# Stacked cross attention: grouped and masked layers alternating, split float32 matmuls

A Trainium2 kernel in raw Bass, and a series of changes to it. Each change is traced through the code, then its result is given.

A prologue projects the context into keys and values, splits the grouped layers' keys, values, and query and output weights into high and low parts, and parks all of these in internal DRAM tensors. Eight iterations (two layer pairs times four batches) then run four phases each: phases 0 and 1 score the two 512-token blocks of a grouped layer, and phases 2 and 3 those of a masked layer. `sync` issues the loads, `tensor` multiplies into PSUM, `scalar` makes high parts and exponentials and stores results, `vector` makes low parts, maxima, sums and residual adds, and `gpsimd` scales the probabilities. The engines are ordered by counted semaphores, whose targets are written from `it`, the phase number `k = 4 * it + ph` and the step `u`. Each block of `X` is loaded from `xs[it]`, updated twice and stored to `xs[it + BATCH]`.

## The inputs

The reference program's inputs, by name, type and shape:

~~~text
x: float32 [4, 1024, 512]
ctx_2048: float32 [4, 64, 1024]
mask_S_fk1: float32 [1024]
mask_S_fk0: float32 [1024]
L0_xattn_wq: float32 [512, 512]
L0_xattn_wk: float32 [1024, 128]
L0_xattn_wv: float32 [1024, 128]
L0_xattn_wo: float32 [512, 512]
L0_xattn_norm_w: float32 [512]
L1_xattn_Wq: float32 [512, 1024]
L1_xattn_Wk: float32 [1024, 1024]
L1_xattn_Wv: float32 [1024, 1024]
L1_xattn_Wo: float32 [1024, 512]
L1_xattn_bo: float32 [512]
L1_xattn_token_indices_A: int32 [2]
L1_xattn_token_indices_B: int32 [2]
L2_xattn_wq: float32 [512, 512]
L2_xattn_wk: float32 [1024, 128]
L2_xattn_wv: float32 [1024, 128]
L2_xattn_wo: float32 [512, 512]
L2_xattn_norm_w: float32 [512]
L3_xattn_Wq: float32 [512, 1024]
L3_xattn_Wk: float32 [1024, 1024]
L3_xattn_Wv: float32 [1024, 1024]
L3_xattn_Wo: float32 [1024, 512]
L3_xattn_bo: float32 [512]
L3_xattn_token_indices_A: int32 [2]
L3_xattn_token_indices_B: int32 [2]
~~~

## The kernel

This version passes the check below.

~~~python
from contextlib import ExitStack
import numpy as np
import concourse.bass as bass
from concourse import mybir
F32 = mybir.dt.float32
F32R = mybir.dt.float32r
I32 = mybir.dt.int32
ALU = mybir.AluOpType
ACT = mybir.ActivationFunctionType
AX_X = mybir.AxisListType.X
P = 128
BATCH = 4
TOKENS = 1024
D = 512
DC = D // P
KEYS = 64
CTX = 1024
CC = CTX // P
HEADS = 16
KVH = 4
HD_G = D // HEADS
HK = HEADS * KEYS
KC = HK // P
BLK = 512
NBLK = TOKENS // BLK
TT = BLK // P
HALF = 512
HH = HALF // KEYS
STEPS = 8
PAIRS = 2
ITS = PAIRS * BATCH
G_SCALE = float(np.float32(1.0) / np.sqrt(np.float32(HD_G)))
M_SCALE = 0.125
SUPPRESS = 20.0
EPS = 1e-5
AUX = TT * NBLK * KEYS + DC
def bass_cross_attention_stack(nc, xT, ctxT, wkvM, wkvG, wqG, woG, wqM, woM, normw, bo, masks, idx, xs):
    ctx = ExitStack()
    with ctx:
        def sb(name, shape, dt=F32):
            return ctx.enter_context(nc.sbuf_tensor(name, shape, dt))
        def sem(name):
            return ctx.enter_context(nc.semaphore(name))
        sKVM = nc.dram_tensor("s_kvm", (8, BATCH, P, 4 * P), F32, kind="Internal").ap()
        sKVMh = sKVM.rearrange("(a h) b p n -> a h b p n", h=2)
        sKG = nc.dram_tensor("s_kg", (PAIRS, BATCH, P, 2, HK), F32, kind="Internal").ap()
        sVG = nc.dram_tensor("s_vg", (PAIRS, BATCH, P, 2, HK), F32, kind="Internal").ap()
        sWG = nc.dram_tensor("s_wg", (PAIRS, 2, P, 2, DC * D), F32, kind="Internal").ap()
        sAux = nc.dram_tensor("s_aux", (PAIRS, P, AUX), F32, kind="Internal").ap()
        foldM = sb("foldM", [P, 2, DC, HK], F32R)
        foldN = sb("foldN", [P, 2, KC, D], F32R)
        qT = foldM[:, :, 0:2, :].rearrange("p s a (b n) -> p s (a b) n", n=BLK)
        kG = foldM[:, :, 2, :]
        oT = foldN[:, :, 0:2, :]
        X = [sb(f"x{b}", [P, DC, BLK]) for b in range(NBLK)]
        xhl = sb("xhl", [P, 2, DC, BLK], F32R)
        xqhl = sb("xqhl", [P, 2, 2, BLK], F32R)
        xsq = sb("xsq", [P, 2, BLK])
        prob = [sb(f"prob{b}", [P, TT, HK]) for b in range(2)]
        pT = sb("pT", [P, 2, 2, BLK], F32R)
        vG = sb("vG", [P, 2, KC, P], F32R)
        wq = sb("wq", [P, 2, DC, D], F32R)
        wo = sb("wo", [P, 2, DC, D], F32R)
        ring = sb("ring", [P, 4, BLK])
        kv = sb("kv", [P, 2, 4 * P])
        aux = sb("aux", [P, AUX])
        ident = sb("ident", [P, P])
        small = sb("small", [P, 64])
        tiny = sb("tiny", [P, 8])
        ssum = small[:, 0:4]
        inv = [small[:, 4:8], small[:, 8:12]]
        mhalf = small[:, 12:16]
        hmax = [small[:, 16:24], small[:, 56:64]]
        hsum = [small[:, 24:32], tiny[:, 0:8]]
        rsum = [small[:, 32:40], small[:, 40:48]]
        gscale = small[:, 49:53]
        ones = small[:, 48:49]
        bias = aux[:, 0:TT * NBLK * KEYS].rearrange("p (t k) -> p t k", k=KEYS)
        bout = aux[:, TT * NBLK * KEYS:AUX]
        def bank(name):
            return ctx.enter_context(nc.psum_tensor(name, [P, 512], F32))
        OB = [bank(f"OB{c}") for c in range(4)]
        TB = bank("TB")
        MX = bank("MX")
        SB = [bank(f"SB{i}") for i in range(2)]
        PB = [TB, MX, SB[0], SB[1]]
        names = ("ctx_in repeated kvp kv_evac g_done g_hi g_stage wsp_in wsp_scaled wsp_hi wsp wsp_st "
                 "c_in c_made c_f c_eq c_m1 c_m2 c_sel c_scale bias_a aux_ok aux_st xcopy zero idented "
                 "ld_wq ld_vg ld_wo ld_kg ld_x0 ld_x1 ld_aux ld_kv stored0 stored1 "
                 "scores biased maxed evac exped hsummed summed normed trans pt_hi pt_lo mixed ot_hi ot_lo "
                 "outd xnew xb_hi xb_lo qchunk qd q_hi q_lo x_hi x_lo x_sq rmsd meand powd invd "
                 "fold fold_hi fold_lo").split()
        S = {n: sem("s_" + n) for n in names}
        w0_in = [sem(f"s_w0_in{i}") for i in range(2)]
        wg_in = [sem(f"s_wg_in{i}") for i in range(2)]
        kv_st = [sem(f"s_kv_st{i}") for i in range(4)]
        g_st = [sem(f"s_g_st{i}") for i in range(4)]
        ld_ring = [sem(f"s_ld_ring{i}") for i in range(4)]
        block = ctx.enter_context(nc.Block())
        cx = prob[0][:, 0:2, :].rearrange("p a (b n) -> p (a b) n", n=BATCH * KEYS)
        w0 = prob[0][:, 2:4, :].rearrange("p a n -> p (a n)").rearrange("p (s c m) -> p s c m", s=2, c=CC)
        stM = prob[1][:, 0:2, :].rearrange("p a (s b m) -> p (a s) b m", s=2, b=BATCH)
        rep = prob[1][:, 2:4, :].rearrange("p a n -> p (a n)").rearrange("p (s c m) -> p s c m", s=2, c=CC)
        wG = X[0][:, :, :].rearrange("p a n -> p (a n)").rearrange("p (s c m) -> p s c m", s=2, c=CC)
        flatM = foldM[:, :, :, :].rearrange("p s c n -> p (s c n)")
        stK = [flatM[:, i * 2048:(i + 1) * 2048].rearrange("p (s b n) -> p s b n", s=2, b=BATCH) for i in range(2)]
        stV = [flatM[:, i * 2048:(i + 1) * 2048].rearrange("p (s t n) -> p s t n", s=2, t=KC) for i in range(2, 4)]
        stW = [foldN[:, :, 4 * i:4 * i + 4, :] for i in range(2)]
        def diagonals(n, bank, part):
            if n < 4:
                return [(stK[n % 2][32 * r:32 * r + 32, part, :, KEYS * r:KEYS * (r + 1)],
                         bank[32 * r:32 * r + 32, 0:BATCH * KEYS].rearrange("p (b k) -> p b k", k=KEYS))
                        for r in range(4)]
            pieces = []
            for a in range(2):
                for odd in range(2):
                    rows, col = slice(64 * a, 64 * a + 64), HD_G * (2 * odd + a)
                    pieces.append((stV[n % 2][rows, part, odd::2, col:col + HD_G],
                                   bank[rows, 0:P].rearrange("p (g d) -> p g d", d=HD_G)))
            return pieces
        def fold_part(ph, t, part):
            if ph == 2:
                return (PB[t % 4][:, :].rearrange("p (c m) -> p c m", c=DC), foldM[:, part, :, t * P:(t + 1) * P])
            return PB[t % 4][:, :], foldN[:, part, t, :]
        @block.sync
        def _(sp):
            sp.dma_start(cx, ctxT).then_inc(S["ctx_in"], 16)
            for j in range(2):
                sp.dma_start(w0[:, j], wkvM[j]).then_inc(w0_in[j], 16)
            sp.dma_start(small[:, 56:60].bitcast(I32), idx[0].partition_broadcast(P)).then_inc(S["c_in"], 16)
            sp.dma_start(small[:, 60:64].bitcast(I32), idx[1].partition_broadcast(P)).then_inc(S["c_in"], 16)
            sp.dma_start(xsq[:, 0, 0:16], masks).then_inc(S["c_in"], 16)
            sp.dma_start(xsq[:, 0, 16:24], normw).then_inc(S["c_in"], 16)
            sp.dma_start(xsq[:, 0, 24:32], bo).then_inc(S["c_in"], 16)
            sp.dma_start(xs[0:BATCH], xT).then_inc(S["xcopy"], 16)
            def kv_weights(n, j):
                sp.wait_ge(S["kvp"], n - 1)
                sp.dma_start(w0[:, j % 2], wkvM[n]).then_inc(w0_in[j % 2], 16)
            kv_weights(2, 0)
            kv_weights(3, 3)
            with sp.Fori(1, 8) as g:
                for j in range(4):
                    kv_weights(4 * g + j, j)
            for n in range(4):
                if n >= 2:
                    sp.wait_ge(S["g_done"], 4 * (n - 1))
                sp.dma_start(wG[:, n % 2], wkvG[n // 2, n % 2]).then_inc(wg_in[n % 2], 16)
            for n in range(4):
                if n >= 1:
                    sp.wait_ge(S["wsp"], n)
                sp.dma_start(X[1][:, :, :], (wqG if n % 2 == 0 else woG)[n // 2]).then_inc(S["wsp_in"], 16)
            def body(it, first):
                if first:
                    lp, b, it2 = 0, 0, 0
                    value = lambda factor, plus=0: factor * it + plus
                else:
                    known = {}
                    def value(factor, plus=0):
                        if (factor, plus) not in known:
                            known[factor, plus] = sp.snap(factor * it + plus)
                        return known[factor, plus]
                    lp, b = sp.snap(it // BATCH), (it - BATCH * (it // BATCH)).with_bounds(min_val=0, max_val=BATCH - 1)
                    for factor, plus in ([(16, -16), (32, -23), (16, 0), (16, -8), (32, 0)] + [(16, n - 3) for n in range(4)]
                                         + [(8, n) for n in range(1, 9)] + [(16, n) for n in range(1, 13)]):
                        value(factor, plus)
                if first:
                    sp.wait_ge(S["wsp_st"], 4 * 16)
                    for i in range(4):
                        sp.wait_ge(g_st[i], 4 * 16)
                        sp.wait_ge(kv_st[i], 8 * 16)
                    sp.wait_ge(S["aux_st"], 2 * 16)
                    sp.wait_ge(S["xcopy"], 16)
                else:
                    sp.wait_ge(S["stored0"], value(16, -16))
                    sp.wait_ge(S["stored1"], value(16, -16))
                    sp.wait_ge(S["scores"], value(32, -23))
                sp.dma_start(wq[:, :, :, :].bitcast(F32).rearrange("p s c n -> p s (c n)"), sWG[lp, 0]
                             ).then_inc(S["ld_wq"], 16)
                def ring_load(n, src):
                    if n < 4:
                        if not first:
                            sp.wait_ge(S["fold"], value(16, n - 3))
                    elif n < 12:
                        sp.wait_ge(S["x_lo"], value(8, n - 3))
                        sp.wait_ge(S["x_sq"], value(8, n - 3))
                    else:
                        sp.wait_ge(S["fold"], value(16, n - 11))
                    sp.dma_start(ring[:, n % 4], src).then_inc(ld_ring[n % 4], 16)
                for c in range(DC):
                    ring_load(c, xs[it, 0, :, c, :])
                if not first:
                    sp.wait_ge(S["outd"], value(16, -8))
                sp.dma_start(vG[:, :, :, :].bitcast(F32).rearrange("p s t m -> p s (t m)"), sVG.rearrange("l b p s n -> (l b) p s n")[it]
                             ).then_inc(S["ld_vg"], 16)
                sp.dma_start(wo[:, :, :, :].bitcast(F32).rearrange("p s c n -> p s (c n)"), sWG[lp, 1]
                             ).then_inc(S["ld_wo"], 16)
                if not first:
                    sp.wait_ge(S["scores"], value(32))
                sp.dma_start(kG.bitcast(F32), sKG.rearrange("l b p s n -> (l b) p s n")[it]).then_inc(S["ld_kg"], 16)
                for c in range(DC):
                    ring_load(4 + c, xs[it, 1, :, c, :])
                if not first:
                    sp.wait_ge(S["stored0"], value(16))
                sp.dma_start(X[0][:, :, :], xs[it, 0]).then_inc(S["ld_x0"], 16)
                if not first:
                    sp.wait_ge(S["fold"], value(16))
                sp.dma_start(kv[:, :, :], sKVMh[lp * 2, :, b].rearrange("h p n -> p h n")).then_inc(S["ld_kv"], 16)
                for t in range(4):
                    ring_load(8 + t, wqM[lp, t])
                if not first:
                    sp.wait_ge(S["xnew"], value(16))
                sp.dma_start(aux[:, :], sAux[lp]).then_inc(S["ld_aux"], 16)
                if not first:
                    sp.wait_ge(S["stored1"], value(16))
                sp.dma_start(X[1][:, :, :], xs[it, 1]).then_inc(S["ld_x1"], 16)
                for t in range(4, KC):
                    ring_load(8 + t, wqM[lp, t])
                sp.wait_ge(S["fold"], value(16, 8))
                sp.dma_start(kv[:, :, :], sKVMh[lp * 2 + 1, :, b].rearrange("h p n -> p h n")).then_inc(S["ld_kv"], 16)
                for t in range(KC):
                    ring_load(16 + t, woM[lp, t])
            body(0, True)
            with sp.Fori(1, ITS) as it:
                body(it, False)
            sp.wait_ge(S["stored0"], 16 * ITS)
            sp.wait_ge(S["stored1"], 16 * ITS)
        @block.tensor
        def _(pe):
            def three(out, a_hi, a_lo, b_hi, b_lo, start, stop):
                pe.matmul(out, a_hi, b_hi, start=start, stop=False)
                pe.matmul(out, a_hi, b_lo, start=False, stop=False)
                return pe.matmul(out, a_lo, b_hi, start=False, stop=stop)
            pe.wait_ge(S["ctx_in"], 16)
            def kv_job(half, j):
                pe.wait_ge(w0_in[j % 2], 16 * (half + 1))
                for c in range(CC):
                    last = pe.matmul(OB[j][:, 0:BATCH * KEYS], w0[:, j % 2, c, :], cx[:, c, :],
                                     start=(c == 0), stop=(c == CC - 1))
                last.then_inc(S["kvp"], 1)
            for j in range(4):
                kv_job(j // 2, j)
            with pe.Fori(1, 8) as g:
                for j in range(4):
                    pe.wait_ge(S["kv_evac"], 4 * g + j - 3)
                    kv_job(2 * g + j // 2, j)
            for lp in range(PAIRS):
                for n in range(8):
                    i = 8 * lp + n
                    pe.wait_ge(S["repeated"], i + 1)
                    if n == 4:
                        pe.wait_ge(wg_in[1], 16 * (lp + 1))
                    if i >= 4:
                        pe.wait_ge(S["g_stage"], i - 3)
                    else:
                        pe.wait_ge(S["kv_evac"], 32)
                    for c in range(CC):
                        lhsT = rep[:, i % 2, c, :]
                        rhs = cx[:, c, :] if n < 4 else wG[:, 1, c, :]
                        out = OB[i % 4][:, 0:BATCH * KEYS if n < 4 else P]
                        last = pe.matmul(out, lhsT, rhs, start=(c == 0), stop=(c == CC - 1))
                    last.then_inc(S["g_done"], 1)
            pe.wait_ge(S["idented"], 4)
            pe.wait_ge(S["g_stage"], 16)
            def q_bound(it, ph, first):
                k = 4 * it + ph
                a = 2 * it + ph
                pe.wait_ge(S["ld_wq"], 16 * (it + 1))
                for c in range(DC):
                    pe.wait_ge(S["x_lo"], 4 * a + c + 1)
                    for j in range(4):
                        if c == 0 and not (first and ph == 0):
                            if j == 0 and not (first and ph == 1):
                                pe.wait_ge(S["pt_lo"], 8 * (k - 1))
                            elif j == 0:
                                pe.wait_ge(S["q_lo"], 1)
                            elif j == 1 and ph == 0:
                                pe.wait_ge(S["fold_lo"], 16 * it)
                            elif j == 1:
                                pe.wait_ge(S["q_lo"], 4 * a)
                            else:
                                pe.wait_ge(S["evac"], 8 * k + j - 3)
                        last = three(PB[j][:, :], wq[:, 0, c, j * P:(j + 1) * P], wq[:, 1, c, j * P:(j + 1) * P],
                                     xqhl[:, 0, c % 2, :], xqhl[:, 1, c % 2, :], c == 0, c == DC - 1)
                        if c == DC - 1:
                            last.then_inc(S["qd"], 1)
                    pe.wait_ge(S["x_sq"], 4 * a + c + 1)
                    if c == 0 and not first:
                        pe.wait_ge(S["xnew"], 4 * (k - 1))
                    elif c == 0 and ph == 1:
                        pe.wait_ge(S["rmsd"], 1)
                    for tt in range(TT):
                        last = pe.matmul(OB[3][:, tt * DC + c:tt * DC + c + 1], xsq[:, c % 2, tt * P:(tt + 1) * P],
                                         ones, start=True, stop=True)
                    last.then_inc(S["qchunk"], 1)
            def fold_bound(it, ph):
                k = 4 * it + ph
                pe.wait_ge(S["ld_kv"], 16 * (2 * it + ph - 1))
                for t in range(KC):
                    i = 8 * (ph - 2) + t
                    pe.wait_ge(ld_ring[t % 4], 16 * (6 * it + 2 + i // 4 + 1))
                    if t >= 4:
                        pe.wait_ge(S["fold_lo"], 16 * it + i - 3)
                    elif t == 0:
                        pe.wait_ge(S["pt_lo"], 8 * (k - 1))
                    elif t == 1:
                        pe.wait_ge(S["ot_lo"], 4 * (2 * it + ph - 1))
                    else:
                        pe.wait_ge(S["evac"], 8 * k + t - 3)
                    blk = kv[:, t // 4, (t % 4) * P:(t % 4 + 1) * P]
                    if ph == 2:
                        for c in range(DC):
                            last = pe.matmul(PB[t % 4][:, c * P:(c + 1) * P], ring[:, t % 4, c * P:(c + 1) * P], blk,
                                             start=True, stop=True)
                    else:
                        last = pe.matmul(PB[t % 4][:, :], blk, ring[:, t % 4, :], start=True, stop=True)
                    last.then_inc(S["fold"], 1)
            def transposes(it, ph, t, tail=False):
                k = 4 * it + ph
                pr = prob[(ph - 1) % 2]
                pe.wait_ge(S["normed"], 8 * (k - 1) + 4 * (t // 4) + 4)
                if t > 0 or tail:
                    pe.wait_ge(S["pt_lo"], 8 * (k - 1) + t)
                elif ph < 2:
                    pe.wait_ge(S["q_lo"], 4 * (2 * it + ph) + 1)
                else:
                    pe.wait_ge(S["fold_lo"], 16 * it + 8 * (ph - 2) + 5)
                for tt in range(TT):
                    last = pe.transpose(TB[:, tt * P:(tt + 1) * P], pr[:, tt, t * P:(t + 1) * P], ident[:, :])
                last.then_inc(S["trans"], 1)
            def open_out(it, ph, c, first, tail=False):
                k = 4 * it + ph
                if not (first and ph == 1):
                    pe.wait_ge(S["xnew"], 4 * (k - 2) + c + 1)
                if c == 3 and ph < 2 and not tail:
                    pe.wait_ge(S["rmsd"], 2 * it + ph + 1)
            def product(it, ph, t, first, tail=False):
                k = 4 * it + ph
                pe.wait_ge(S["pt_lo"], 8 * (k - 1) + t + 1)
                if ph in (0, 3):
                    if ph == 3:
                        pe.wait_ge(S["fold_lo"], 16 * it + 8 + t + 1)
                    for c in range(DC):
                        if t == 0:
                            open_out(it, ph, c, first, tail)
                        last = three(OB[c][:, :], foldN[:, 0, t, c * P:(c + 1) * P], foldN[:, 1, t, c * P:(c + 1) * P],
                                     pT[:, t % 2, 0, :], pT[:, t % 2, 1, :], t == 0, t == KC - 1)
                        if t == KC - 1:
                            last.then_inc(S["outd"], 1)
                    return
                a = 2 * it + ph - 1
                if t == 0:
                    pe.wait_ge(S["ld_vg"], 16 * (it + 1))
                if t % 2 == 0:
                    if t > 0:
                        pe.wait_ge(S["ot_lo"], 4 * a + t // 2)
                    elif ph == 1:
                        pe.wait_ge(S["q_lo"], 4 * (a + 1) + 2)
                    else:
                        pe.wait_ge(S["fold_lo"], 16 * it + 6)
                last = three(MX[:, :], vG[:, 0, t, :], vG[:, 1, t, :], pT[:, t % 2, 0, :], pT[:, t % 2, 1, :],
                             t % 2 == 0, t % 2 == 1)
                if t % 2 == 1:
                    last.then_inc(S["mixed"], 1)
            def out_part(it, ph, j, part, first):
                a = 2 * it + ph - 1
                pe.wait_ge(S["ot_lo"], 4 * a + j + 1)
                if j == 0:
                    pe.wait_ge(S["ld_wo"], 16 * (it + 1))
                for c in (2 * part, 2 * part + 1):
                    if j == 0:
                        open_out(it, ph, c, first)
                    last = three(OB[c][:, :], wo[:, 0, j, c * P:(c + 1) * P], wo[:, 1, j, c * P:(c + 1) * P],
                                 oT[:, 0, j % 2, :], oT[:, 1, j % 2, :], j == 0, j == 3)
                    if j == 3:
                        last.then_inc(S["outd"], 1)
            def scores(it, ph, u):
                k = 4 * it + ph
                hf, tt = u // 4, u % 4
                if u >= 2:
                    pe.wait_ge(S["evac"], 8 * k + u - 1)
                out = SB[u % 2]
                tok = slice(tt * P, (tt + 1) * P)
                if ph < 2:
                    a = 2 * it + ph
                    if u == 0:
                        pe.wait_ge(S["q_lo"], 4 * a + 3)
                        pe.wait_ge(S["ld_kg"], 16 * (it + 1))
                    if u == 1:
                        pe.wait_ge(S["q_lo"], 4 * a + 4)
                    for i in range(2):
                        j = 2 * hf + i
                        last = three(out[:, i * 256:(i + 1) * 256], qT[:, 0, j, tok], qT[:, 1, j, tok],
                                     kG[:, 0, j * 256:(j + 1) * 256], kG[:, 1, j * 256:(j + 1) * 256], True, True)
                else:
                    if u == 0:
                        pe.wait_ge(S["fold_lo"], 16 * it + 8 * (ph - 2) + 7)
                    if u == 1:
                        pe.wait_ge(S["fold_lo"], 16 * it + 8 * (ph - 2) + 8)
                    for c in range(DC):
                        if u == 0:
                            pe.wait_ge(S["xb_hi"], 4 * (2 * it + ph - 2) + c + 1)
                            pe.wait_ge(S["xb_lo"], 4 * (2 * it + ph - 2) + c + 1)
                        last = three(out[:, :], xhl[:, 0, c, tok], xhl[:, 1, c, tok],
                                     foldM[:, 0, c, hf * HALF:(hf + 1) * HALF], foldM[:, 1, c, hf * HALF:(hf + 1) * HALF],
                                     c == 0, c == DC - 1)
                last.then_inc(S["scores"], 1)
            def phase(it, ph, first, tail=False):
                out_of = not (first and ph == 0)
                grouped = ph in (1, 2)
                for u in range(STEPS):
                    if out_of:
                        transposes(it, ph, u, tail)
                        if u > 0:
                            product(it, ph, u - 1, first, tail)
                        if grouped and u >= 3:
                            out_part(it, ph, (u - 3) // 2, (u - 3) % 2, first)
                    if not tail:
                        scores(it, ph, u)
                if out_of:
                    product(it, ph, KC - 1, first, tail)
                    if grouped:
                        out_part(it, ph, 2, 1, first)
                        out_part(it, ph, 3, 0, first)
                        out_part(it, ph, 3, 1, first)
            def body(it, first):
                for ph in range(4):
                    if ph < 2:
                        q_bound(it, ph, first)
                    else:
                        fold_bound(it, ph)
                    phase(it, ph, first)
            body(0, True)
            with pe.Fori(1, ITS) as it:
                body(it, False)
            phase(ITS, 0, False, tail=True)
        @block.scalar
        def _(act):
            def kv_store(g, j, first):
                act.wait_ge(S["kv_evac"], 4 * g + j + 1)
                act.dma_start(sKVM[g].rearrange("b p n -> p b n")[:, :, j * P:(j + 1) * P], stM[:, j]
                              ).then_inc(kv_st[j], 16)
            for j in range(4):
                kv_store(0, j, True)
            with act.Fori(1, 8) as g:
                for j in range(4):
                    kv_store(g, j, False)
            act.wait_ge(S["zero"], 2)
            for lp in range(PAIRS):
                for n in range(8):
                    i = 8 * lp + n
                    act.wait_ge(S["g_done"], i + 1)
                    s = n % 2 + 2 * (n // 4)
                    if i >= 8 or n % 4 >= 2:
                        act.wait_ge(g_st[s], 16 * (2 * lp + (n % 4) // 2))
                    for dst, src in diagonals(n, OB[i % 4], 0):
                        last = act.activation(dst, src, ACT.Copy)
                    last.then_inc(S["g_hi"], 1)
                    act.wait_ge(S["g_stage"], i + 1)
                    if n < 4:
                        act.dma_start(sKG[lp].rearrange("b p s n -> p s b n")[:, :, :, n * 256:(n + 1) * 256],
                                      stK[n % 2].bitcast(F32)).then_inc(g_st[s], 16)
                    else:
                        act.dma_start(sVG[lp, n - 4], stV[n % 2].bitcast(F32).rearrange("p s t m -> p s (t m)")
                                      ).then_inc(g_st[s], 16)
            for n in range(4):
                act.wait_ge(S["wsp_scaled"], n + 1)
                if n >= 2:
                    act.wait_ge(S["wsp_st"], 16 * n)
                for c in range(DC):
                    last = act.activation(stW[n % 2][:, 0, c, :], X[1][:, c, :], ACT.Copy)
                last.then_inc(S["wsp_hi"], 1)
                act.wait_ge(S["wsp"], n + 1)
                act.dma_start(sWG[n // 2, n % 2], stW[n % 2].bitcast(F32).rearrange("p s c n -> p s (c n)")
                              ).then_inc(S["wsp_st"], 16)
            def body(it, first):
                for ph in range(4):
                    k = 4 * it + ph
                    if ph < 2:
                        a = 2 * it + ph
                        for c in range(DC):
                            act.wait_ge(ld_ring[c], 16 * (6 * it + ph + 1))
                            if not (first and ph == 0 and c < 2):
                                act.wait_ge(S["qchunk"], 4 * a + c - 1)
                            act.activation(xqhl[:, 0, c % 2, :], ring[:, c, :], ACT.Copy).then_inc(S["x_hi"], 1)
                            act.activation(xsq[:, c % 2, :], ring[:, c, :], ACT.Square).then_inc(S["x_sq"], 1)
                        for j in range(4):
                            act.wait_ge(S["qd"], 4 * a + j + 1)
                            act.activation(qT[:, 0, j, :], PB[j][:, :], ACT.Copy).then_inc(S["q_hi"], 1)
                    else:
                        for t in range(KC):
                            act.wait_ge(S["fold"], 16 * it + 8 * (ph - 2) + t + 1)
                            src, dst = fold_part(ph, t, 0)
                            act.activation(dst, src, ACT.Copy).then_inc(S["fold_hi"], 1)
                    out_of = not (first and ph == 0)
                    grouped = ph in (1, 2)
                    for u in range(STEPS):
                        if out_of:
                            pt_hi(k, u)
                        if grouped and u >= 2 and u % 2 == 0:
                            ot_hi(2 * it + ph - 1, u // 2 - 1)
                        if u == 1 and ph == 0 and not first:
                            store(it - 1, 0)
                        if u == 1 and ph == 1 and not first:
                            store(it - 1, 1)
                        act.wait_ge(S["evac"], 8 * k + u + 1)
                        own = prob[ph % 2][:, u % 4, (u // 4) * HALF:(u // 4 + 1) * HALF]
                        if ph < 2:
                            if u == 0:
                                act.wait_ge(S["invd"], 2 * it + ph + 1)
                            act.activation(own, own, ACT.Exp, scale=inv[ph][:, u % 4:u % 4 + 1]).then_inc(S["exped"], 1)
                        else:
                            act.activation(own, own, ACT.Exp).then_inc(S["exped"], 1)
                    if grouped:
                        ot_hi(2 * it + ph - 1, 3)
                        for c in range(DC):
                            act.wait_ge(S["xnew"], 4 * (k - 1) + c + 1)
                            act.activation(xhl[:, 0, c, :], X[ph - 1][:, c, :], ACT.Copy).then_inc(S["xb_hi"], 1)
            def pt_hi(k, t):
                act.wait_ge(S["trans"], 8 * (k - 1) + t + 1)
                act.activation(pT[:, t % 2, 0, :], TB[:, :], ACT.Copy).then_inc(S["pt_hi"], 1)
            def ot_hi(a, j):
                act.wait_ge(S["mixed"], 4 * a + j + 1)
                act.activation(oT[:, 0, j % 2, :], MX[:, :], ACT.Copy).then_inc(S["ot_hi"], 1)
            def store(it, blk):
                act.wait_ge(S["xnew"], 16 * it + 4 * (3 + blk))
                act.dma_start(xs[it + BATCH, blk], X[blk][:, :, :]).then_inc(S[f"stored{blk}"], 16)
            body(0, True)
            with act.Fori(1, ITS) as it:
                body(it, False)
            store(ITS - 1, 0)
            for t in range(KC):
                pt_hi(4 * ITS, t)
            store(ITS - 1, 1)
        @block.vector
        def _(dve):
            def lo_part(out, psum, hi):
                return dve.tensor_tensor(out, psum, hi.bitcast(F32), ALU.subtract)
            dve.memset(stM, 0.0).then_inc(S["zero"], 1)
            dve.memset(flatM.bitcast(F32), 0.0).then_inc(S["zero"], 1)
            dve.memset(small[:, 12:16], -0.5).then_inc(S["idented"], 1)
            dve.memset(gscale, G_SCALE).then_inc(S["idented"], 1)
            dve.memset(ones, 1.0).then_inc(S["idented"], 1)
            dve.wait_ge(S["zero"], 2)
            def kv_stage(g, j, first):
                dve.wait_ge(S["kvp"], 4 * g + j + 1)
                if not first:
                    dve.wait_ge(kv_st[j], 16 * g)
                for r in range(2):
                    rows = slice(64 * r, 64 * r + 64)
                    last = dve.tensor_copy(stM[rows, j, :, 64 * r:64 * r + 64],
                                           OB[j][rows, 0:256].rearrange("p (b k) -> p b k", k=KEYS))
                last.then_inc(S["kv_evac"], 1)
            for j in range(4):
                kv_stage(0, j, True)
            with dve.Fori(1, 8) as g:
                for j in range(4):
                    kv_stage(g, j, False)
            for lp in range(PAIRS):
                for n in range(8):
                    i = 8 * lp + n
                    dve.wait_ge(S["g_hi"], i + 1)
                    for (dst, src), (hi, _) in zip(diagonals(n, OB[i % 4], 1), diagonals(n, OB[i % 4], 0)):
                        last = lo_part(dst, src, hi)
                    last.then_inc(S["g_stage"], 1)
            for n in range(4):
                dve.wait_ge(S["wsp_in"], 16 * (n + 1))
                if n == 0:
                    dve.wait_ge(S["c_in"], 5 * 16)
                for c in range(DC):
                    last = dve.tensor_scalar(X[1][:, c, :], X[1][:, c, :],
                                             xsq[:, 0, 16 + 4 * (n // 2) + c:17 + 4 * (n // 2) + c] if n % 2 == 0
                                             else 1.0, None, ALU.mult)
                last.then_inc(S["wsp_scaled"], 1)
                dve.wait_ge(S["wsp_scaled"], n + 1)
                dve.wait_ge(S["wsp_hi"], n + 1)
                for c in range(DC):
                    last = lo_part(stW[n % 2][:, 1, c, :], X[1][:, c, :], stW[n % 2][:, 0, c, :])
                last.then_inc(S["wsp"], 1)
            dve.tensor_copy(xsq[:, 1, 0:8], small[:, 56:64].bitcast(I32)).then_inc(S["c_f"], 1)
            dve.tensor_scalar(xsq[:, 0, 32:48], xsq[:, 0, 0:16], SUPPRESS, -SUPPRESS, ALU.mult, ALU.add
                              ).then_inc(S["c_scale"], 1)
            dve.wait_ge(S["c_f"], 1)
            dve.wait_ge(S["c_scale"], 1)
            dve.wait_ge(S["c_made"], 2)
            keys = ring[:, 0, 0:2 * KEYS].rearrange("p (w k) -> p w k", w=2)
            for lp in range(PAIRS):
                sel = [ring[:, 1, i * KEYS:(i + 1) * KEYS] for i in range(8)]
                if lp:
                    dve.wait_ge(S["bias_a"], 16 * lp)
                for m in range(2):
                    for s in range(2):
                        for w in range(2):
                            last = dve.tensor_scalar(sel[4 * m + 2 * s + w], keys[:, w, :],
                                                     xsq[:, 1, 4 * lp + 2 * m + s:4 * lp + 2 * m + s + 1], None,
                                                     ALU.is_equal)
                last.then_inc(S["c_eq"], 1)
                dve.wait_ge(S["c_eq"], lp + 1)
                for m in range(2):
                    dve.tensor_tensor(sel[4 * m], sel[4 * m], sel[4 * m + 1], ALU.max)
                    last = dve.tensor_tensor(sel[4 * m + 2], sel[4 * m + 2], sel[4 * m + 3], ALU.max)
                last.then_inc(S["c_m1"], 1)
                dve.wait_ge(S["c_m1"], lp + 1)
                for m in range(2):
                    last = dve.tensor_tensor(sel[4 * m + 1], sel[4 * m], sel[4 * m + 2], ALU.max)
                last.then_inc(S["c_m2"], 1)
                dve.wait_ge(S["c_m2"], lp + 1)
                selA, selB = sel[1], sel[5]
                dve.tensor_tensor(sel[3], selA, selB, ALU.is_gt).then_inc(S["c_sel"], 1)
                if lp:
                    dve.wait_ge(S["aux_st"], 16 * lp)
                for t in range(TT * NBLK):
                    dve.tensor_scalar(bias[:, t, :], selB, xsq[:, 0, 40 + t:41 + t], None, ALU.mult
                                      ).then_inc(S["bias_a"], 1)
                dve.wait_ge(S["bias_a"], 8 * (2 * lp + 1))
                dve.wait_ge(S["c_sel"], lp + 1)
                for t in range(TT * NBLK):
                    dve.scalar_tensor_tensor(out=bias[:, t, :], in0=sel[3], scalar=xsq[:, 0, 32 + t:33 + t],
                                             in1=bias[:, t, :], op0=ALU.mult, op1=ALU.add).then_inc(S["bias_a"], 1)
                dve.tensor_copy(bout, xsq[:, 0, 24 + 4 * lp:28 + 4 * lp]).then_inc(S["aux_ok"], 1)
            def pt_lo(k, t):
                dve.wait_ge(S["pt_hi"], 8 * (k - 1) + t + 1)
                lo_part(pT[:, t % 2, 1, :], TB[:, :], pT[:, t % 2, 0, :]).then_inc(S["pt_lo"], 1)
            def ot_lo(a, j):
                dve.wait_ge(S["ot_hi"], 4 * a + j + 1)
                lo_part(oT[:, 1, j % 2, :], MX[:, :], oT[:, 0, j % 2, :]).then_inc(S["ot_lo"], 1)
            def evac(it, ph, u, first):
                k = 4 * it + ph
                own = prob[ph % 2][:, u % 4, (u // 4) * HALF:(u // 4 + 1) * HALF].rearrange("p (h k) -> p h k", k=KEYS)
                bank = SB[u % 2][:, :].rearrange("p (h k) -> p h k", k=KEYS)
                dve.wait_ge(S["scores"], 8 * k + u + 1)
                if ph >= 2:
                    if ph == 2 and u == 0:
                        dve.wait_ge(S["ld_aux"], 16 * (it + 1))
                    row = bias[:, (ph - 2) * TT + u % 4, :].unsqueeze(1).broadcast_to([P, HH, KEYS])
                    dve.scalar_tensor_tensor(out=own, in0=bank, scalar=M_SCALE, in1=row, op0=ALU.mult, op1=ALU.add
                                             ).then_inc(S["biased"], 1)
                    dve.wait_ge(S["biased"], 16 * it + 8 * (ph - 2) + u + 1)
                    bank = own
                if not (first and ph == 0 and u < 2):
                    dve.wait_ge(S["evac"], 8 * k + u - 1)
                dve.reduce_max(hmax[u % 2], bank, AX_X).then_inc(S["maxed"], 1)
                dve.wait_ge(S["maxed"], 8 * k + u + 1)
                dve.tensor_tensor(own, bank, hmax[u % 2].unsqueeze(2).broadcast_to([P, HH, KEYS]), ALU.subtract
                                  ).then_inc(S["evac"], 1)
            def sums(k, ph, u, first):
                dve.wait_ge(S["exped"], 8 * k + u + 1)
                own = prob[ph % 2][:, u % 4, (u // 4) * HALF:(u // 4 + 1) * HALF].rearrange("p (h k) -> p h k", k=KEYS)
                if not (first and ph == 0 and u < 2):
                    dve.wait_ge(S["summed"], 8 * k + u - 1)
                dve.reduce_sum(hsum[u % 2], own, AX_X).then_inc(S["hsummed"], 1)
                dve.wait_ge(S["hsummed"], 8 * k + u + 1)
                if not (first and ph == 0 and u < 2):
                    dve.wait_ge(S["normed"], 8 * k + u - 1)
                dve.reciprocal(rsum[u % 2], hsum[u % 2]).then_inc(S["summed"], 1)
            def xnew(it, ph, c):
                k = 4 * it + ph
                blk = (ph - 1) % 2
                dve.wait_ge(S["outd"], 4 * (k - 1) + c + 1)
                if ph in (1, 2):
                    if c == 0:
                        dve.wait_ge(S[f"ld_x{blk}"], 16 * (it + 1))
                    dve.tensor_tensor(X[blk][:, c, :], OB[c][:, :], X[blk][:, c, :], ALU.add).then_inc(S["xnew"], 1)
                else:
                    dve.scalar_tensor_tensor(out=X[blk][:, c, :], in0=OB[c][:, :], scalar=bout[:, c:c + 1],
                                             in1=X[blk][:, c, :], op0=ALU.add, op1=ALU.add).then_inc(S["xnew"], 1)
            def body(it, first):
                for ph in range(4):
                    k = 4 * it + ph
                    if ph < 2:
                        a = 2 * it + ph
                        for j in range(4):
                            dve.wait_ge(S["q_hi"], 4 * a + j + 1)
                            lo_part(qT[:, 1, j, :], PB[j][:, :], qT[:, 0, j, :]).then_inc(S["q_lo"], 1)
                            if j == 1:
                                dve.wait_ge(S["qchunk"], 4 * a + 4)
                                dve.reduce_sum(ssum, OB[3][:, 0:TT * DC].rearrange("p (t c) -> p t c", c=DC), AX_X
                                               ).then_inc(S["rmsd"], 1)
                                dve.wait_ge(S["rmsd"], a + 1)
                                dve.tensor_scalar(inv[ph], ssum, 1.0 / D, EPS, ALU.mult, ALU.add
                                                  ).then_inc(S["meand"], 1)
                    else:
                        for t in range(KC):
                            dve.wait_ge(S["fold_hi"], 16 * it + 8 * (ph - 2) + t + 1)
                            (src, hi), (_, lo) = fold_part(ph, t, 0), fold_part(ph, t, 1)
                            lo_part(lo, src, hi).then_inc(S["fold_lo"], 1)
                    out_of = not (first and ph == 0)
                    grouped = ph in (1, 2)
                    for u in range(STEPS):
                        if out_of:
                            pt_lo(k, u)
                        if grouped and u >= 2 and u % 2 == 0:
                            ot_lo(2 * it + ph - 1, u // 2 - 1)
                        evac(it, ph, u, first)
                        if u > 0:
                            sums(k, ph, u - 1, first)
                    sums(k, ph, STEPS - 1, first)
                    if grouped:
                        ot_lo(2 * it + ph - 1, 3)
                    if out_of:
                        for c in range(DC):
                            xnew(it, ph, c)
            body(0, True)
            with dve.Fori(1, ITS) as it:
                body(it, False)
            for t in range(KC):
                pt_lo(4 * ITS, t)
            for c in range(DC):
                xnew(ITS, 0, c)
        @block.gpsimd
        def _(pool):
            pool.iota(ring[:, 0, 0:KEYS], [[1, KEYS]], base=0, channel_multiplier=0,
                      allow_small_or_imprecise_dtypes=True).then_inc(S["c_made"], 1)
            pool.iota(ring[:, 0, KEYS:2 * KEYS], [[1, KEYS]], base=-KEYS, channel_multiplier=0,
                      allow_small_or_imprecise_dtypes=True).then_inc(S["c_made"], 1)
            pool.memset(ident[:, :], 0.0).then_inc(S["powd"], 1)
            pool.wait_ge(S["powd"], 1)
            pool.affine_select(out=ident[:, :], in_=ident[:, :], compare_op=ALU.not_equal, fill=1.0, base=0,
                               pattern=[[-1, P]], channel_multiplier=1).then_inc(S["idented"], 1)
            pool.wait_ge(S["ctx_in"], 16)
            for i in range(8 * PAIRS):
                n = i % 8
                if n == 0:
                    pool.wait_ge(wg_in[0], 16 * (i // 8 + 1))
                if i >= 2:
                    pool.wait_ge(S["g_done"], i - 1)
                if n < 4:
                    src, times, width = wG[:, 0, :, n * HD_G:(n + 1) * HD_G], 4, HD_G
                else:
                    src, times, width = cx[:, :, (n - 4) * KEYS:(n - 3) * KEYS], 2, KEYS
                pool.tensor_copy(rep[:, i % 2].rearrange("p c (r m) -> p c r m", r=times),
                                 src.unsqueeze(2).broadcast_to([P, CC, times, width])).then_inc(S["repeated"], 1)
            for lp in range(PAIRS):
                pool.wait_ge(S["aux_ok"], lp + 1)
                pool.wait_ge(S["bias_a"], 16 * (lp + 1))
                pool.dma_start(sAux[lp], aux[:, :]).then_inc(S["aux_st"], 16)
            pool.wait_ge(S["idented"], 4)
            def body(it, first):
                for ph in range(4):
                    k = 4 * it + ph
                    a = 2 * it + ph
                    if ph < 2:
                        for c in range(DC):
                            pool.wait_ge(S["x_hi"], 4 * a + c + 1)
                            if not (first and ph == 0 and c < 2):
                                pool.wait_ge(S["qchunk"], 4 * a + c - 1)
                            pool.tensor_tensor(xqhl[:, 1, c % 2, :], ring[:, c, :], xqhl[:, 0, c % 2, :].bitcast(F32),
                                               ALU.subtract).then_inc(S["x_lo"], 1)
                        pool.wait_ge(S["meand"], a + 1)
                        pool.tensor_tensor(inv[ph], inv[ph], mhalf, ALU.pow).then_inc(S["powd"], 1)
                        pool.wait_ge(S["powd"], a + 2)
                        pool.tensor_tensor(inv[ph], inv[ph], gscale, ALU.mult).then_inc(S["invd"], 1)
                    for u in range(STEPS):
                        own = prob[ph % 2][:, u % 4, (u // 4) * HALF:(u // 4 + 1) * HALF
                                           ].rearrange("p (h k) -> p h k", k=KEYS)
                        pool.wait_ge(S["summed"], 8 * k + u + 1)
                        pool.tensor_tensor(own, own, rsum[u % 2].unsqueeze(2).broadcast_to([P, HH, KEYS]), ALU.mult
                                           ).then_inc(S["normed"], 1)
                    if ph in (1, 2):
                        for c in range(DC):
                            pool.wait_ge(S["xb_hi"], 4 * (2 * it + ph - 1) + c + 1)
                            pool.tensor_tensor(xhl[:, 1, c, :], X[ph - 1][:, c, :], xhl[:, 0, c, :].bitcast(F32),
                                               ALU.subtract).then_inc(S["xb_lo"], 1)
            body(0, True)
            with pool.Fori(1, ITS) as it:
                body(it, False)
def _chunked(w):
    return w.reshape(-1, P, w.shape[1]).transpose(1, 0, 2)
def kernel(**inputs):
    import numpy as _np
    import concourse.bacc as _bacc
    from concourse import mybir as _mybir
    from concourse.bass_utils import run_bass_kernel_spmd as _run
    h = {n: _np.asarray(a) for n, a in inputs.items()}
    masked, grouped = ("L1_xattn_", "L3_xattn_"), ("L0_xattn_", "L2_xattn_")
    col_blocks = lambda w: w.reshape(CC, P, KC, P).transpose(2, 1, 0, 3)
    data = {
        "xT": h["x"].reshape(BATCH, NBLK, BLK, DC, P).transpose(0, 1, 4, 3, 2),
        "ctxT": h["ctx_2048"].reshape(BATCH * KEYS, CC, P).transpose(2, 1, 0),
        "wkvM": _np.concatenate([col_blocks(h[m + w]) for m in masked for w in ("Wk", "Wv")]),
        "wkvG": _np.stack([_np.stack([_chunked(h[g + w]) for w in ("wk", "wv")]) for g in grouped]),
        "wqG": _np.stack([_chunked(h[g + "wq"]) for g in grouped]),
        "woG": _np.stack([_chunked(h[g + "wo"]) for g in grouped]),
        "wqM": _np.stack([h[m + "Wq"].T.reshape(KC, P, D) for m in masked]),
        "woM": _np.stack([h[m + "Wo"].reshape(KC, P, D) for m in masked]),
        "normw": _np.concatenate([h[g + "norm_w"].reshape(DC, P).T for g in grouped], axis=1),
        "bo": _np.concatenate([h[m + "bo"].reshape(DC, P).T for m in masked], axis=1),
        "masks": _np.concatenate([h[m].reshape(TOKENS // P, P).T for m in ("mask_S_fk1", "mask_S_fk0")], axis=1),
        "idx": _np.stack([_np.concatenate([h[m + "token_indices_A"], h[m + "token_indices_B"]]) for m in masked]),
    }
    nc = _bacc.Bacc("TRN2", target_bir_lowering=False, num_devices=1)
    arrays, args = {}, []
    for name, a in data.items():
        a = _np.ascontiguousarray(a)
        arrays[f"in_{name}_dram"] = a
        args.append(nc.dram_tensor(f"in_{name}_dram", a.shape, _mybir.dt.from_np(a.dtype), kind="ExternalInput").ap())
    shape = (ITS + BATCH, NBLK, P, DC, BLK)
    args.append(nc.dram_tensor("out_0_dram", shape, _mybir.dt.float32, kind="ExternalOutput").ap())
    bass_cross_attention_stack(nc, *args)
    r = _run(nc, [arrays], core_ids=[0])
    xs = r.results[0]["out_0_dram"]
    return _np.ascontiguousarray(xs[ITS:].transpose(0, 1, 4, 3, 2)).reshape(BATCH, TOKENS, D)
~~~

## The check

Each version is built for the chip and then run in the instruction-level simulator with its race detector on. The run must end, and the outputs must be finite and agree with the reference within bounds. A version can fail by a data race (a PSUM bank conflict among them), a semaphore race, a deadlock, NaN or inf, wrong values, a read of memory that it has not written, or a refusal by the build. The simulator fills memory that was never written with NaN and refuses most reads of bytes that still belong to an earlier tile.

## Change 1, to the kernel above

~~~diff
--- before.py
+++ after.py
@@ -173,7 +173,7 @@
                 else:
                     sp.wait_ge(S["stored0"], value(16, -16))
                     sp.wait_ge(S["stored1"], value(16, -16))
-                    sp.wait_ge(S["scores"], value(32, -23))
+                    sp.wait_ge(S["qd"], value(8))
                 sp.dma_start(wq[:, :, :, :].bitcast(F32).rearrange("p s c n -> p s (c n)"), sWG[lp, 0]
                              ).then_inc(S["ld_wq"], 16)
                 def ring_load(n, src):
~~~

From the second iteration on, the load of `wq` waits for `qd` at `value(8)` instead of for `scores` at `value(32, -23)`. Two things are to be checked: whether `qd` at `8 * it` is reached only after both earlier `q_bound` calls have finished reading `wq`, and whether `value(8)`, absent from the list evaluated at the top of `body`, yields the right count there.

`wq` is read in `q_bound`. At `c == DC - 1` each of the four `j` gives one `qd`, so a call adds 4 and an iteration adds 8. The count `8 * it` comes from phase 1 of iteration `it - 1`, on the last matmul at `c` = 3, `j` = 3. The Trainium skill's page "TensorE: Matmul & The Clock Gate" says that MATMULs complete in program order, so every earlier read of `wq` is over by then. The wait can also be met: `sync` has already passed `fold` at `16 * (it - 1) + 12`, which the tensor engine gives in phase 3, behind that `q_bound`. The loads that follow keep their own waits, on `fold`, `outd` and `scores` at `value(32)`.

`value(8)` has the key `(8, 0)`. The list holds `(8, 1)` to `(8, 8)`, so the key is not in `known`, and `sp.snap(factor * it + plus)` is evaluated just ahead of this wait, in the same pass. For `it` from 1 to 7 it gives 8 to 56, exactly the counts above.

Verdict: it passes the check.

Result: the version passed the check.

## Change 2, to the kernel above

~~~diff
--- before.py
+++ after.py
@@ -85,7 +85,7 @@
         SB = [bank(f"SB{i}") for i in range(2)]
         PB = [TB, MX, SB[0], SB[1]]
         names = ("ctx_in repeated kvp kv_evac g_done g_hi g_stage wsp_in wsp_scaled wsp_hi wsp wsp_st "
-                 "c_in c_made c_f c_eq c_m1 c_m2 c_sel c_scale bias_a aux_ok aux_st xcopy zero idented "
+                 "c_in c_made c_f c_eq c_m1 c_m2 c_sel c_scale bias_a aux_ok aux_st zero idented "
                  "ld_wq ld_vg ld_wo ld_kg ld_x0 ld_x1 ld_aux ld_kv stored0 stored1 "
                  "scores biased maxed evac exped hsummed summed normed trans pt_hi pt_lo mixed ot_hi ot_lo "
                  "outd xnew xb_hi xb_lo qchunk qd q_hi q_lo x_hi x_lo x_sq rmsd meand powd invd "
@@ -132,7 +132,8 @@
             sp.dma_start(xsq[:, 0, 0:16], masks).then_inc(S["c_in"], 16)
             sp.dma_start(xsq[:, 0, 16:24], normw).then_inc(S["c_in"], 16)
             sp.dma_start(xsq[:, 0, 24:32], bo).then_inc(S["c_in"], 16)
-            sp.dma_start(xs[0:BATCH], xT).then_inc(S["xcopy"], 16)
+            sp.dma_start(xs[0:BATCH, 0], xT[:, 0]).then_inc(S["stored0"], 16)
+            sp.dma_start(xs[0:BATCH, 1], xT[:, 1]).then_inc(S["stored1"], 16)
             def kv_weights(n, j):
                 sp.wait_ge(S["kvp"], n - 1)
                 sp.dma_start(w0[:, j % 2], wkvM[n]).then_inc(w0_in[j % 2], 16)
@@ -160,7 +161,7 @@
                             known[factor, plus] = sp.snap(factor * it + plus)
                         return known[factor, plus]
                     lp, b = sp.snap(it // BATCH), (it - BATCH * (it // BATCH)).with_bounds(min_val=0, max_val=BATCH - 1)
-                    for factor, plus in ([(16, -16), (32, -23), (16, 0), (16, -8), (32, 0)] + [(16, n - 3) for n in range(4)]
+                    for factor, plus in ([(16, 16), (32, -23), (16, 0), (16, -8), (32, 0)] + [(16, n - 3) for n in range(4)]
                                          + [(8, n) for n in range(1, 9)] + [(16, n) for n in range(1, 13)]):
                         value(factor, plus)
                 if first:
@@ -169,10 +170,11 @@
                         sp.wait_ge(g_st[i], 4 * 16)
                         sp.wait_ge(kv_st[i], 8 * 16)
                     sp.wait_ge(S["aux_st"], 2 * 16)
-                    sp.wait_ge(S["xcopy"], 16)
+                    sp.wait_ge(S["stored0"], 16)
+                    sp.wait_ge(S["stored1"], 16)
                 else:
-                    sp.wait_ge(S["stored0"], value(16, -16))
-                    sp.wait_ge(S["stored1"], value(16, -16))
+                    sp.wait_ge(S["stored0"], value(16))
+                    sp.wait_ge(S["stored1"], value(16))
                     sp.wait_ge(S["scores"], value(32, -23))
                 sp.dma_start(wq[:, :, :, :].bitcast(F32).rearrange("p s c n -> p s (c n)"), sWG[lp, 0]
                              ).then_inc(S["ld_wq"], 16)
@@ -200,7 +202,7 @@
                 for c in range(DC):
                     ring_load(4 + c, xs[it, 1, :, c, :])
                 if not first:
-                    sp.wait_ge(S["stored0"], value(16))
+                    sp.wait_ge(S["stored0"], value(16, 16))
                 sp.dma_start(X[0][:, :, :], xs[it, 0]).then_inc(S["ld_x0"], 16)
                 if not first:
                     sp.wait_ge(S["fold"], value(16))
@@ -222,8 +224,8 @@
             body(0, True)
             with sp.Fori(1, ITS) as it:
                 body(it, False)
-            sp.wait_ge(S["stored0"], 16 * ITS)
-            sp.wait_ge(S["stored1"], 16 * ITS)
+            sp.wait_ge(S["stored0"], 16 * (ITS + 1))
+            sp.wait_ge(S["stored1"], 16 * (ITS + 1))
         @block.tensor
         def _(pe):
             def three(out, a_hi, a_lo, b_hi, b_lo, start, stop):
~~~

The initial copy of `xT` is split by block and counted on `stored0` and `stored1` instead of `xcopy`, and several waits on those semaphores are restated. Two things are to be checked: whether the wait before the load of `X[0]` covers the previous iteration's store from it, and whether the wait before the load of `X[1]` covers the previous iteration's store from it.

Each `stored` semaphore now starts with 16 from its half of `xT`, and every `store` adds 16. `store(it - 1, 0)` thus brings `stored0` to `16 * it + 16`. The wait ahead of the load of `X[0]` asks for `value(16, 16)`, the same number, so that load follows the store.

Ahead of the load of `X[1]` stands `sp.wait_ge(S["stored1"], value(16))`. At `it` = 1 it asks for 16, the initial copy alone, which `body(0, True)` has already waited for. `store(0, 1)` would bring 32 and is not covered. The guard left is `xnew` at `value(16)`, 16, taken for `aux`.

`store(0, 1)` is issued by `scalar` in phase 1 at `u == 1`, and it too waits for `xnew` at 16. It does not wait for `ld_x1` at 32. Once `xnew` is 16, `sync` may write `xs[1, 1]` into `X[1]` while `scalar` reads `X[1]` for `xs[4, 1]`, on two queues. No semaphore orders the two DMAs, so the store can send batch 1's input as batch 0's result.

Verdict: it fails with a data race.

Result: the version failed with a data race.

~~~text
RaceCondition: Single-core race (core 0)
READ(x1) without proper synchronization with prior op WRITE(x1) that updates s_ld_x1 to 32, but this READ only waited on s_ld_x1 >= 16. Both are SDMA packets (numbered per (queue, engine) ring, over the whole run, in the order their producers registered them): prior is packets on HWDGE queue of SP (qSPDynamicHW) engines 0,1,2,3,4,5,6,7,8,9,10,11,12,13,14,15 (#100 on engine 0); current is packets on HWDGE queue of Activation (qActDynamicHW) engines 0,1,2,3,4,5,6,7,8,9,10,11,12,13,14,15 (#53 on engine 0): different DMA queues, and nothing but a waited semaphore orders packets across queues. Reme [cut]
[cut]
~~~

## Change 3, to the kernel above

~~~diff
--- before.py
+++ after.py
@@ -66,12 +66,11 @@
         aux = sb("aux", [P, AUX])
         ident = sb("ident", [P, P])
         small = sb("small", [P, 64])
-        tiny = sb("tiny", [P, 8])
         ssum = small[:, 0:4]
         inv = [small[:, 4:8], small[:, 8:12]]
         mhalf = small[:, 12:16]
-        hmax = [small[:, 16:24], small[:, 56:64]]
-        hsum = [small[:, 24:32], tiny[:, 0:8]]
+        hmax = small[:, 16:24]
+        hsum = small[:, 24:32]
         rsum = [small[:, 32:40], small[:, 40:48]]
         gscale = small[:, 49:53]
         ones = small[:, 48:49]
@@ -623,7 +622,7 @@
             def ot_lo(a, j):
                 dve.wait_ge(S["ot_hi"], 4 * a + j + 1)
                 lo_part(oT[:, 1, j % 2, :], MX[:, :], oT[:, 0, j % 2, :]).then_inc(S["ot_lo"], 1)
-            def evac(it, ph, u, first):
+            def evac(it, ph, u):
                 k = 4 * it + ph
                 own = prob[ph % 2][:, u % 4, (u // 4) * HALF:(u // 4 + 1) * HALF].rearrange("p (h k) -> p h k", k=KEYS)
                 bank = SB[u % 2][:, :].rearrange("p (h k) -> p h k", k=KEYS)
@@ -636,22 +635,18 @@
                                              ).then_inc(S["biased"], 1)
                     dve.wait_ge(S["biased"], 16 * it + 8 * (ph - 2) + u + 1)
                     bank = own
-                if not (first and ph == 0 and u < 2):
-                    dve.wait_ge(S["evac"], 8 * k + u - 1)
-                dve.reduce_max(hmax[u % 2], bank, AX_X).then_inc(S["maxed"], 1)
+                dve.reduce_max(hmax, bank, AX_X).then_inc(S["maxed"], 1)
                 dve.wait_ge(S["maxed"], 8 * k + u + 1)
-                dve.tensor_tensor(own, bank, hmax[u % 2].unsqueeze(2).broadcast_to([P, HH, KEYS]), ALU.subtract
+                dve.tensor_tensor(own, bank, hmax.unsqueeze(2).broadcast_to([P, HH, KEYS]), ALU.subtract
                                   ).then_inc(S["evac"], 1)
             def sums(k, ph, u, first):
                 dve.wait_ge(S["exped"], 8 * k + u + 1)
                 own = prob[ph % 2][:, u % 4, (u // 4) * HALF:(u // 4 + 1) * HALF].rearrange("p (h k) -> p h k", k=KEYS)
-                if not (first and ph == 0 and u < 2):
-                    dve.wait_ge(S["summed"], 8 * k + u - 1)
-                dve.reduce_sum(hsum[u % 2], own, AX_X).then_inc(S["hsummed"], 1)
+                dve.reduce_sum(hsum, own, AX_X).then_inc(S["hsummed"], 1)
                 dve.wait_ge(S["hsummed"], 8 * k + u + 1)
                 if not (first and ph == 0 and u < 2):
                     dve.wait_ge(S["normed"], 8 * k + u - 1)
-                dve.reciprocal(rsum[u % 2], hsum[u % 2]).then_inc(S["summed"], 1)
+                dve.reciprocal(rsum[u % 2], hsum).then_inc(S["summed"], 1)
             def xnew(it, ph, c):
                 k = 4 * it + ph
                 blk = (ph - 1) % 2
@@ -690,7 +685,7 @@
                             pt_lo(k, u)
                         if grouped and u >= 2 and u % 2 == 0:
                             ot_lo(2 * it + ph - 1, u // 2 - 1)
-                        evac(it, ph, u, first)
+                        evac(it, ph, u)
                         if u > 0:
                             sums(k, ph, u - 1, first)
                     sums(k, ph, STEPS - 1, first)
~~~

The paired buffers behind `hmax` and `hsum` become single slices of `small`, `tiny` goes, and the waits on `evac` and `summed` before the two reductions are removed. Two things are to be checked: whether `reduce_max` overwrites `hmax` only after the previous step's subtraction has read it, and whether `reduce_sum` overwrites `hsum` only after the previous step's `reciprocal` has read it.

`reduce_max` writes columns 16 to 23 of `small`, and the `tensor_tensor` that gives `evac` reads them. In phase 0 of `body(0, True)`, `out_of` is false and step 0 calls no `sums`. Step 0's subtraction is then followed on `vector` directly by step 1's wait for `scores` at 2 and its `reduce_max`. On `tensor`, `scores` waits for `evac` only when `u >= 2`, so `scores` reaches 2 whether or not that subtraction has finished. The Trainium skill's page "VectorE: DVE Perf Modes" says that an op that is not held starts earlier than the end of the one in front. All operands here start in quadrant 0 and there is no pointer scalar, so nothing holds `reduce_max`. Step 1 overwrites `hmax` unordered with step 0's read.

`hsum` has a second fault. Step 7's `sums` directly follows step 6's `reciprocal`, and before its `reduce_sum` it waits only for `exped` at `8 * k + 8`. That `Exp` depends on a subtraction queued ahead of the `reciprocal`. Step 1 precedes step 7, so the race on `hmax` is met first.

Verdict: it fails with a data race.

Result: the version failed with a data race.

~~~text
RaceCondition: Single-core race (core 0)
WRITE(small) without proper synchronization with prior op READ(small) which is DVE instruction #239, but this WRITE is only synchronized with DVE instructions through #238.
Prior Instruction I-4496 : DVE TensorTensor wait:S[s_maxed]>=1 out=[dt.float32@prob0_set:[[4096, 128], [1, 512]]] in=[dt.float32@SB0_set:[[512, 128], [1, 512]], dt.float32@small_set+16:[[64, 128], [1, 8], [0, 64]]] op=AluOpType.subtract  update:S[s_evac]++1
Current Instruction I-4498 : DVE TensorReduce wait:S[s_scores]>=2 out=[dt.float32@small_set+16:[[64, 128], [1, 8]]] in=[dt.float32@SB1_set:[[512, 128], [64, 8], [1, 64]]] op=AluOpType.max axis=AxisListType.X  update:S[s_maxed]++1
~~~

## Change 4, to the kernel above

~~~diff
--- before.py
+++ after.py
@@ -85,7 +85,7 @@
         SB = [bank(f"SB{i}") for i in range(2)]
         PB = [TB, MX, SB[0], SB[1]]
         names = ("ctx_in repeated kvp kv_evac g_done g_hi g_stage wsp_in wsp_scaled wsp_hi wsp wsp_st "
-                 "c_in c_made c_f c_eq c_m1 c_m2 c_sel c_scale bias_a aux_ok aux_st xcopy zero idented "
+                 "c_in c_made c_f c_eq c_m1 c_m2 c_sel c_scale bias_a aux_ok aux_st zero idented "
                  "ld_wq ld_vg ld_wo ld_kg ld_x0 ld_x1 ld_aux ld_kv stored0 stored1 "
                  "scores biased maxed evac exped hsummed summed normed trans pt_hi pt_lo mixed ot_hi ot_lo "
                  "outd xnew xb_hi xb_lo qchunk qd q_hi q_lo x_hi x_lo x_sq rmsd meand powd invd "
@@ -132,7 +132,8 @@
             sp.dma_start(xsq[:, 0, 0:16], masks).then_inc(S["c_in"], 16)
             sp.dma_start(xsq[:, 0, 16:24], normw).then_inc(S["c_in"], 16)
             sp.dma_start(xsq[:, 0, 24:32], bo).then_inc(S["c_in"], 16)
-            sp.dma_start(xs[0:BATCH], xT).then_inc(S["xcopy"], 16)
+            sp.dma_start(xs[0:BATCH, 0], xT[:, 0]).then_inc(S["stored0"], 16)
+            sp.dma_start(xs[0:BATCH, 1], xT[:, 1]).then_inc(S["stored1"], 16)
             def kv_weights(n, j):
                 sp.wait_ge(S["kvp"], n - 1)
                 sp.dma_start(w0[:, j % 2], wkvM[n]).then_inc(w0_in[j % 2], 16)
@@ -160,7 +161,7 @@
                             known[factor, plus] = sp.snap(factor * it + plus)
                         return known[factor, plus]
                     lp, b = sp.snap(it // BATCH), (it - BATCH * (it // BATCH)).with_bounds(min_val=0, max_val=BATCH - 1)
-                    for factor, plus in ([(16, -16), (32, -23), (16, 0), (16, -8), (32, 0)] + [(16, n - 3) for n in range(4)]
+                    for factor, plus in ([(16, 16), (32, -23), (16, 0), (16, -8), (32, 0)] + [(16, n - 3) for n in range(4)]
                                          + [(8, n) for n in range(1, 9)] + [(16, n) for n in range(1, 13)]):
                         value(factor, plus)
                 if first:
@@ -169,10 +170,11 @@
                         sp.wait_ge(g_st[i], 4 * 16)
                         sp.wait_ge(kv_st[i], 8 * 16)
                     sp.wait_ge(S["aux_st"], 2 * 16)
-                    sp.wait_ge(S["xcopy"], 16)
+                    sp.wait_ge(S["stored0"], 16)
+                    sp.wait_ge(S["stored1"], 16)
                 else:
-                    sp.wait_ge(S["stored0"], value(16, -16))
-                    sp.wait_ge(S["stored1"], value(16, -16))
+                    sp.wait_ge(S["stored0"], value(16))
+                    sp.wait_ge(S["stored1"], value(16))
                     sp.wait_ge(S["scores"], value(32, -23))
                 sp.dma_start(wq[:, :, :, :].bitcast(F32).rearrange("p s c n -> p s (c n)"), sWG[lp, 0]
                              ).then_inc(S["ld_wq"], 16)
@@ -200,7 +202,7 @@
                 for c in range(DC):
                     ring_load(4 + c, xs[it, 1, :, c, :])
                 if not first:
-                    sp.wait_ge(S["stored0"], value(16))
+                    sp.wait_ge(S["stored0"], value(16, 16))
                 sp.dma_start(X[0][:, :, :], xs[it, 0]).then_inc(S["ld_x0"], 16)
                 if not first:
                     sp.wait_ge(S["fold"], value(16))
@@ -211,7 +213,7 @@
                     sp.wait_ge(S["xnew"], value(16))
                 sp.dma_start(aux[:, :], sAux[lp]).then_inc(S["ld_aux"], 16)
                 if not first:
-                    sp.wait_ge(S["stored1"], value(16))
+                    sp.wait_ge(S["stored1"], value(16, 16))
                 sp.dma_start(X[1][:, :, :], xs[it, 1]).then_inc(S["ld_x1"], 16)
                 for t in range(4, KC):
                     ring_load(8 + t, wqM[lp, t])
@@ -222,8 +224,8 @@
             body(0, True)
             with sp.Fori(1, ITS) as it:
                 body(it, False)
-            sp.wait_ge(S["stored0"], 16 * ITS)
-            sp.wait_ge(S["stored1"], 16 * ITS)
+            sp.wait_ge(S["stored0"], 16 * (ITS + 1))
+            sp.wait_ge(S["stored1"], 16 * (ITS + 1))
         @block.tensor
         def _(pe):
             def three(out, a_hi, a_lo, b_hi, b_lo, start, stop):
~~~

The initial copy of `xT` is split by block and counted on `stored0` and `stored1`, `xcopy` is dropped, and the waits of `sync` on both semaphores are restated. Two things are to be checked: whether every restated wait counts the initial copy plus the stores it needs, and whether increments from the `sync` copies and the `scalar` stores reach each semaphore in a fixed order.

Each semaphore receives 16 from its copy and 16 from each of eight `store` calls. `body(0, True)` waits for 16 on both, so `xs[0:BATCH]` is filled before the first read. At the top of pass `it`, `value(16)` covers the copy and the stores of iterations 0 to `it - 2`; the pass reads `xs[it]`, which comes from the copy or from the store of iteration `it - 4`. Ahead of `X[0]` and `X[1]`, `value(16, 16)` is `16 * it + 16`, the count that the store of `it - 1` completes, so its read of `X` is over. The closing 144 is the copy plus eight stores. The awaited stores sit in phases 0 and 1 at `u == 1`, and `sync` issues the loads needed up to there ahead of these waits.

`store(it, blk)` waits for `xnew`, whose adds wait for `ld_x0` or `ld_x1` at `16 * (it + 1)`. `sync` issues that load only after the same `stored` semaphore has reached `16 * it + 16`. The copy, then each store in turn, has therefore landed before the next is issued, and no two share a semaphore in flight.

Verdict: it passes the check.

Result: the version passed the check.

## Change 5, on top of change 4

~~~diff
--- before.py
+++ after.py
@@ -224,8 +224,8 @@
             body(0, True)
             with sp.Fori(1, ITS) as it:
                 body(it, False)
-            sp.wait_ge(S["stored0"], 16 * (ITS + 1))
-            sp.wait_ge(S["stored1"], 16 * (ITS + 1))
+            sp.wait_ge(S["stored0"], 16 * ITS)
+            sp.wait_ge(S["stored1"], 16 * ITS)
         @block.tensor
         def _(pe):
             def three(out, a_hi, a_lo, b_hi, b_lo, start, stop):
~~~

The two closing waits of `sync` on `stored0` and `stored1` go from `16 * (ITS + 1)` to `16 * ITS`. Two things are to be checked: whether those counts, which include the initial copies, are reached only after the last `store` of each block has landed in `xs`, and whether the run cannot end while either of those stores is in flight.

`scalar` calls `store` for iterations 0 to 6 inside its loop and for iteration 7 after it, eight times per block. With 16 from the initial copy, each semaphore ends at 16 + 8 * 16 = 144. `16 * ITS` is 128, which is the copy and the stores of iterations 0 to 6. In its last pass, `it` = 7, `sync` has already waited for `value(16, 16)`, also 128, on both semaphores. The closing waits therefore pass at once and cover neither `store(ITS - 1, 0)` nor `store(ITS - 1, 1)`.

At the end `scalar` issues the first of these two, runs eight `pt_hi`, and issues the second as its final instruction. Each is a `dma_start` whose `then_inc` comes when the data has landed. The waits on `stored0` and `stored1` all belong to `sync`, and their largest count is 128. The steps from 128 to 144 have no waiter, so the block can end with both DMAs in flight. They carry `xs[11]`, which the host reads through `xs[ITS:]` as the last batch.

Verdict: it fails with a semaphore race.

Result: the version failed with a semaphore race.

~~~text
SemaphoreRace: The program ends on core 0 but no engine of the core is ordered after these semaphore increments. Wait for each on core 0 before the program ends (a plain Pool drain also waits for Pool's own DMAs):
  semaphore $133 s_stored0: Activation (I-4203) (incremented it to 144)
  semaphore $134 s_stored1: Activation (I-4221) (incremented it to 144)
~~~
